# Q/K stacks widened to all 128 partitions, with zero and one filler rows and the row-maximum rows moved

A Trainium2 kernel in raw Bass, reviewed for correctness before it was run.

## The reference

~~~python
import numpy as np
import jax
import jax.numpy as jnp
def _softmax(x, axis=-1):
    return jax.nn.softmax(x, axis=axis)
def _gelu(x):
    return jax.nn.gelu(x, approximate=True)
def _silu(x):
    return jax.nn.silu(x)
def _sigmoid(x):
    return jax.nn.sigmoid(x)
def _layernorm(x, axis=-1, eps=1e-05):
    m = jnp.mean(x, axis=axis, keepdims=True)
    v = jnp.var(x, axis=axis, keepdims=True)
    return (x - m) / jnp.sqrt(v + eps)
def _scatter_add(tgt, idx, src, axis=0):
    return tgt.at[idx].add(src)
def _segment_sum(src, seg, n):
    return jax.ops.segment_sum(src, seg, n)
kernel_name = 'mk_adaln_d1_jaxref_r4_ba4b26'
def setup_inputs(seed: int=0):
    np.random.seed(seed)
    _w = jnp.asarray
    def _L0_attn_setup():
        import jax, jax.numpy as jnp
        import numpy as np
        NUM_HEADS = 16
        key = jax.random.key(seed)
        k1, k2, k3, k4 = jax.random.split(key, 4)
        B, N, D = (4, 512, 256)
        inputs = jax.random.normal(k1, (B, N, D), dtype=jnp.float32)
        w_in = jax.random.normal(k2, (3 * D, D), dtype=jnp.float32) * D ** (-0.5)
        w_out = jax.random.normal(k3, (D, D), dtype=jnp.float32) * D ** (-0.5)
        b_out = jax.random.normal(k4, (D,), dtype=jnp.float32) * 0.02
        return {'inputs': inputs, 'w_in': w_in, 'w_out': w_out, 'b_out': b_out}
    _L0_attn_in = _L0_attn_setup()
    def _L0_ffn_setup():
        import jax, jax.numpy as jnp
        import numpy as np
        DIM = 256
        def _reference_tuple_inner(x, W_r, W_k, W_v, mu_r, mu_k):
            B, T, C = x.shape
            x_prev = jnp.concatenate([jnp.zeros((B, 1, C), x.dtype), x[:, :-1, :]], axis=1)
            xr = mu_r * x + (1.0 - mu_r) * x_prev
            xk = mu_k * x + (1.0 - mu_k) * x_prev
            r = jax.nn.sigmoid(jnp.einsum('btc,dc->btd', xr, W_r))
            k = jnp.einsum('btc,dc->btd', xk, W_k)
            k_act = jnp.square(jax.nn.relu(k))
            out = r * jnp.einsum('btc,dc->btd', k_act, W_v)
            new_state = x[:, -1, :]
            return (out, new_state)
        key = jax.random.key(seed)
        ks = jax.random.split(key, 6)
        B, T, C = (8, 512, DIM)
        x = jax.random.normal(ks[0], (B, T, C), dtype=jnp.float32)
        s = 1.0 / np.sqrt(C)
        W_r = jax.random.uniform(ks[1], (C, C), jnp.float32, -s, s)
        W_k = jax.random.uniform(ks[2], (C, C), jnp.float32, -s, s)
        W_v = jax.random.uniform(ks[3], (C, C), jnp.float32, -s, s)
        mu_r = jax.random.uniform(ks[4], (C,), jnp.float32)
        mu_k = jax.random.uniform(ks[5], (C,), jnp.float32)
        return {'x': x, 'W_r': W_r, 'W_k': W_k, 'W_v': W_v, 'mu_r': mu_r, 'mu_k': mu_k}
    _L0_ffn_in = _L0_ffn_setup()
    _L0_c = _w((lambda *s: np.random.randn(*s).astype(np.float32) * 0.05)(8, 256))
    _L0_wmod = _w((lambda *s: np.random.randn(*s).astype(np.float32) * 0.05)(256, 6 * 256) * 256 ** (-0.5))
    _d = {'L0_attn_inputs': _L0_attn_in['inputs'], 'L0_attn_w_in': _L0_attn_in['w_in'], 'L0_attn_w_out': _L0_attn_in['w_out'], 'L0_attn_b_out': _L0_attn_in['b_out'], 'L0_ffn_W_r': _L0_ffn_in['W_r'], 'L0_ffn_W_k': _L0_ffn_in['W_k'], 'L0_ffn_W_v': _L0_ffn_in['W_v'], 'L0_ffn_mu_r': _L0_ffn_in['mu_r'], 'L0_ffn_mu_k': _L0_ffn_in['mu_k'], 'L0_c': _L0_c, 'L0_wmod': _L0_wmod}
    _x0 = _d['L0_attn_inputs']
    _d['L0_attn_inputs'] = jax.random.normal(jax.random.fold_in(jax.random.key(seed), 1), (8, 1024, 256), dtype=_x0.dtype)
    del _x0
    return _d
def reference(L0_attn_inputs, L0_attn_w_in, L0_attn_w_out, L0_attn_b_out, L0_ffn_W_r, L0_ffn_W_k, L0_ffn_W_v, L0_ffn_mu_r, L0_ffn_mu_k, L0_c, L0_wmod):
    def _L0_attn_ref(inputs, w_in, w_out, b_out):
        import jax, jax.numpy as jnp
        import numpy as np
        NUM_HEADS = 16
        B, N, D = inputs.shape
        H = NUM_HEADS
        Hd = D // H
        qkv = jnp.einsum('bnd,ed->bne', inputs, w_in)
        q, k, v = jnp.split(qkv, 3, axis=-1)
        q = q.reshape(B, N, H, Hd).transpose(0, 2, 1, 3)
        k = k.reshape(B, N, H, Hd).transpose(0, 2, 1, 3)
        v = v.reshape(B, N, H, Hd).transpose(0, 2, 1, 3)
        scores = jnp.einsum('bhqd,bhkd->bhqk', q, k) * Hd ** (-0.5)
        causal = jnp.triu(jnp.ones((N, N), dtype=bool), k=1)
        scores = jnp.where(causal, -jnp.inf, scores)
        attn = jax.nn.softmax(scores, axis=-1)
        out = jnp.einsum('bhqk,bhkd->bhqd', attn, v)
        out = out.transpose(0, 2, 1, 3).reshape(B, N, D)
        return jnp.einsum('bnd,ed->bne', out, w_out) + b_out
    def _L0_ffn_ref(x, W_r, W_k, W_v, mu_r, mu_k):
        import jax, jax.numpy as jnp
        import numpy as np
        DIM = 256
        def _reference_tuple_inner(x, W_r, W_k, W_v, mu_r, mu_k):
            B, T, C = x.shape
            x_prev = jnp.concatenate([jnp.zeros((B, 1, C), x.dtype), x[:, :-1, :]], axis=1)
            xr = mu_r * x + (1.0 - mu_r) * x_prev
            xk = mu_k * x + (1.0 - mu_k) * x_prev
            r = jax.nn.sigmoid(jnp.einsum('btc,dc->btd', xr, W_r))
            k = jnp.einsum('btc,dc->btd', xk, W_k)
            k_act = jnp.square(jax.nn.relu(k))
            out = r * jnp.einsum('btc,dc->btd', k_act, W_v)
            new_state = x[:, -1, :]
            return (out, new_state)
        return _reference_tuple_inner(x, W_r, W_k, W_v, mu_r, mu_k)[0]
    x = L0_attn_inputs
    mod = (_silu(L0_c) @ L0_wmod).reshape(L0_c.shape[0], 6, 1, -1)
    sa, ca, ga, sb, cb, gb = (mod[:, 0], mod[:, 1], mod[:, 2], mod[:, 3], mod[:, 4], mod[:, 5])
    ga = (2 * (ga >= 0) - 1) * jnp.maximum(jnp.abs(ga), 0.25)
    gb = (2 * (gb >= 0) - 1) * jnp.maximum(jnp.abs(gb), 0.25)
    h = _layernorm(x, axis=-1) * (1 + ca) + sa
    x = x + ga * _L0_attn_ref(h, L0_attn_w_in, L0_attn_w_out, L0_attn_b_out)
    h = _layernorm(x, axis=-1) * (1 + cb) + sb
    x = x + gb * _L0_ffn_ref(h, L0_ffn_W_r, L0_ffn_W_k, L0_ffn_W_v, L0_ffn_mu_r, L0_ffn_mu_k)
    return x
_drawn_inputs = setup_inputs
def setup_inputs(seed=0):
    import zlib
    import numpy as np
    out = dict(_drawn_inputs(seed))
    spreads = {}
    factors = {'L0_attn_b_out': 25.454,
     'L0_ffn_W_r': 8.0,
     'L0_ffn_W_k': 3.02,
     'L0_ffn_W_v': 2.769,
     'L0_ffn_mu_r': 8.0,
     'L0_ffn_mu_k': 5.006}
    for name, (base, spread) in spreads.items():
        noise = np.random.default_rng([zlib.crc32(name.encode()), seed]).standard_normal(out[name].shape)
        drawn = base * np.exp(spread * noise) if base else spread * noise
        out[name] = jnp.asarray(drawn.astype(out[name].dtype))
    for name, factor in factors.items():
        out[name] = (out[name] * factor).astype(out[name].dtype)
    return out
~~~

## The kernel before

This version passed the check below.

Parts that the change does not touch are left out, as marked.

~~~python
from contextlib import ExitStack
import concourse.bass as bass
from concourse import mybir
F32 = mybir.dt.float32
F32R = mybir.dt.float32r
BF16 = mybir.dt.bfloat16
I32 = mybir.dt.int32
ALU = mybir.AluOpType
ACT = mybir.ActivationFunctionType
AX_X = mybir.AxisListType.X
P = 128
B, N, D, H = 8, 1024, 256, 16
HD = D // H
KC = D // P
NT = N // P
G = 4
HALF = 512
QT = 256
STEPS = 12
EPS = 1e-5
SCALE = float(HD) ** -0.5
MASKED = -3.0e38
Q_PARTS = (0, 0, 0, 1, 1, 2)
K_PARTS = (0, 1, 2, 0, 1, 0)
ROWS = len(Q_PARTS) * HD
MROWS = 3
FILL = 2 * len(Q_PARTS) * 16
COL_STEPS = [(P * j, HALF, j) for j in range(4)] + [(max(HALF, P * j), N, j) for j in range(NT)]
DIAGONAL = [t for t, (q0, _, j) in enumerate(COL_STEPS) if q0 == P * j]
COL_HEADS = [{1: 4, 2: 2, 3: 1, 4: 1}[(q1 - q0) // P] for q0, q1, _ in COL_STEPS]
COL_FIRST = [sum(G // n for n in COL_HEADS[:t]) for t in range(STEPS + 1)]
COLS = COL_FIRST[STEPS]
MT0_AFTER = 3
def row_units():
    units = []
    for i in range(NT):
        spans = [(0, P * (i + 1))] if i < 4 else [(0, HALF), (HALF, P * (i + 1))]
        for second, (k0, k1) in enumerate(spans):
            width = k1 - k0
            heads = min(G, HALF // width)
            heads = 1 if heads == 3 else heads
            units += [(i, range(h, h + heads), k0, k1, second) for h in range(0, G, heads)]
    return units
ROW_UNITS = row_units()
FIRST_HALF = sum(1 for u in ROW_UNITS if u[0] < 4)
MT0 = FIRST_HALF + MT0_AFTER
ORDER = ROW_UNITS[:MT0] + ["mt0"] + ROW_UNITS[MT0:]
MT1 = len(ORDER)
UNITS = MT1 + 1
PER_STEP = [2, 3, 3, 3, 3, 4, 4, 5, 5, 4, 2, 1]
assert sum(PER_STEP) == len(ORDER)
V_STEPS, QK_STEPS, T_STEPS = (0, 1, 2, 3), (4, 6, 7, 8), (4, 6, 8, 10)
BACK_UNITS = ("out", "norm", "recept", "key", "value")
BACK_STEPS = dict(zip(BACK_UNITS, (2, 5, 9, 10, 13)))
BACK_END = 15
TAIL_LAG = 5
W_QK, W_V, W_O, W_R, W_K, W_F = 0, 1024, 1536, 2048, 2560, 3072
W_ALL = 3584
def build(nc, x, w_in_t, w_out_t, b_out, w_r_t, w_k_t, w_v_t, mu_r, mu_k, c_t, wmod, out):
    x_tiles = x.rearrange("b (t p) c -> b p t c", p=P)
    out_tiles = out.rearrange("b (t p) c -> b p t c", p=P)
    def wait(eng, sem, value):
        if not (isinstance(value, int) and value <= 0):
            eng.wait_ge(sem, value)
    with ExitStack() as ctx:
        def sb(name, shape, dt=F32):
            return ctx.enter_context(nc.sbuf_tensor(name, shape, dt))
        def ps(name, shape, dt=F32):
            return ctx.enter_context(nc.psum_tensor(name, shape, dt))
        def sem(name):
            return ctx.enter_context(nc.semaphore(name))
        passed = {name: sem(f"passed_{name}") for name in ("sp", "pool", "dve")}
        def wait_apart(eng, name, semaphore, value):
            if not (isinstance(value, int) and value <= 0):
                eng.wait_ge(semaphore, value)
                eng.sem_inc(passed[name], 1)
        col_ps = [ps(f"col_ps{i}", [P, HALF]) for i in range(3)]
        row_ps = [ps(f"row_ps{i}", [P, HALF]) for i in range(3)]
        val_ps = ps("val_ps", [P, HALF])
        dense_ps = ps("dense_ps", [P, 2, QT])
        dense_flat = dense_ps[:].rearrange("p a n -> p (a n)")
        w_hi = sb("w_hi", [P, W_ALL], F32R)
        w_lo = sb("w_lo", [P, W_ALL], F32R)
        ident = sb("ident", [P, P])
        ident_bf = sb("ident_bf", [P, P], BF16)
        causal = sb("causal", [P, P], BF16)
        mus = sb("mus", [P, 2, KC])
        neg_half = sb("neg_half", [P, 2])
        mod_t = sb("mod_t", [P, B * 8])
        mod_front = sb("mod_front", [P, 4])
        mod_back = sb("mod_back", [P, 4])
        gates_att = sb("gates_att", [P, 2, D])
        gates_mix = sb("gates_mix", [P, D])
        q_stack = [sb(f"q_stack{i}", [ROWS + MROWS, G, N], BF16) for i in range(2)]
        k_stack = [sb(f"k_stack{i}", [ROWS + MROWS, G, N], BF16) for i in range(2)]
        q_parts = [sb(f"q_part{i}", [P, N], BF16) for i in range(3)]
        k_parts = [sb(f"k_part{i}", [P, N], BF16) for i in range(3)]
        qk_rest = sb("qk_rest", [P, HALF])
        v_ones = sb("v_ones", [P, NT, H, HD, 2])
        weights = sb("weights", [P, 2, G, HALF])
        max_a = sb("max_a", [P, NT, G])
        max_b = sb("max_b", [P, 4, G])
        max_rest = sb("max_rest", [P, 4, G])
        max_parts = [sb(f"max_parts{i}", [P, 4, 3 * G], BF16) for i in range(2)]
        max_rows = [sb(f"max_rows{i}", [3 * G, HALF], BF16) for i in range(2)]
        val_out = [sb(f"val_out{i}", [P, HALF]) for i in range(2)]
        att = sb("att", [P, KC, N])
        sums = [sb(f"sums{i}", [P, G * HALF // 32]) for i in range(2)]
        recips = sb("recips", [P, KC, HALF])
        att_n = sb("att_n", [P, KC, N])
        o_hi = sb("o_hi", [P, KC, QT], F32R)
        o_lo = sb("o_lo", [P, KC, QT], F32R)
        xa = sb("xa", [P, NT, D])
        stats_a = sb("stats_a", [P, 2, 6])
        mv_a = sb("mv_a", [P, 2, 2])
        var_a = sb("var_a", [P, 2])
        rstd_a = sb("rstd_a", [P, 2])
        xn_a = sb("xn_a", [P, 2, D])
        h_full = sb("h_full", [P, KC, QT])
        h_hi = sb("h_hi", [P, KC, N], F32R)
        h_lo = sb("h_lo", [P, KC, N], F32R)
        xq = [sb(f"xq{i}", [P, 2, D]) for i in range(2)]
        gated = sb("gated", [P, 2, D])
        mix_out = sb("mix_out", [P, 2, D])
        stats_c = sb("stats_c", [P, 2, 6])
        mv_c = sb("mv_c", [P, 2, 2])
        var_c = sb("var_c", [P, 2])
        rstd_c = sb("rstd_c", [P, 2])
        xn_c = sb("xn_c", [P, 2, D])
        h2 = [sb(f"h2_{i}", [P, KC, 1 + QT]) for i in range(2)]
        h2_diff = sb("h2_diff", [P, KC, QT])
        mixed = sb("mixed", [P, 2, KC, QT])
# ... lines 133 to 140 left out
        gate_rows = nc.dram_tensor("gate_rows", (B, 3 * D), F32, kind="Internal").ap()
        recip_rows = [nc.dram_tensor(f"recip_rows{i}", (H, HALF), F32, kind="Internal").ap() for i in range(2)]
# ... lines 143 to 302 left out
        BEFORE = {"start": "first", "second": "start", "mid": "second", "last": "mid", "drain": "last"}
# ... lines 304 to 313 left out
        def _(sp):
            sp.dma_start(c_sb.rearrange("p (k b) -> p k b", k=KC),
                         c_t.rearrange("(k p) b -> p k b", p=P)).then_inc(cond_loaded, 16)
            sp.dma_start(wmod_sb, wmod.rearrange("(k p) n -> p k n", p=P)).then_inc(cond_loaded, 16)
            sp.dma_start(xa[:], x_tiles[0:1]).then_inc(xa_in, 16)
            for ap, at, n in ((w_in_t[:, 0:512], W_QK, 512), (w_in_t[:, 512:768], W_V, 256), (w_out_t, W_O, 256),
                              (w_r_t, W_R, 256), (w_k_t, W_K, 256), (w_v_t, W_F, 256)):
                sp.dma_start(w_raw[:, at:at + KC * n].rearrange("p (k n) -> p k n", k=KC),
                             ap.rearrange("(k p) n -> p k n", p=P)).then_inc(w_loaded, 16)
            with nc.allow_non_contiguous_dma("two short columns"):
                sp.dma_start(mus[:, 0, :], mu_r.rearrange("(k p) -> p k", p=P)).then_inc(small_loaded, 16)
                sp.dma_start(mus[:, 1, :], mu_k.rearrange("(k p) -> p k", p=P)).then_inc(small_loaded, 16)
            sp.dma_start(b_rows, b_out.rearrange("(a n) -> a n", a=1).partition_broadcast(B)
                         .rearrange("q a n -> q (a n)")).then_inc(small_loaded, 16)
            def store_gates():
                sp.wait_ge(gates_done, 1)
                sp.dma_start(gate_rows, gate_out.rearrange("p a n -> p (a n)")).then_inc(gate_stored, 16)
                sp.wait_ge(gate_stored, 16)
            def hold(semaphore, value):
                wait_apart(sp, "sp", semaphore, value)
            def fill_stacks(b, s, half, sides):
                buf = s % 2
                hold(cols_ready, exp_index(b, s - 2, COLS if half else COL_FIRST[8]))
                hold(parts_done, b * 8 + (8 * (s // 4) + 4 * (s % 4 // 2) + 2 * (half + 1)))
                lo = 64 * (s % 2)
                cols = slice(HALF * half, HALF * (half + 1))
                for side in sides:
                    stack, parts, which = ((q_stack, q_parts, Q_PARTS), (k_stack, k_parts, K_PARTS))[side]
                    for r, part in enumerate(which):
                        sp.dma_start(stack[buf][HD * r:HD * (r + 1), :, cols],
                                     parts[part][lo:lo + 64, cols]).then_inc(stack_filled[buf][half], 16)
            def place_values(b, s, half):
                hold(val_copied, b * (2 * G) + (2 * s + half + 1))
                cols = slice(HALF * half, HALF * (half + 1))
                sp.dma_start(att[64 * (s % 2):64 * (s % 2) + 64, s // 2, cols],
                             val_out[half][0:P:2, :]).then_inc(att_placed[half], 16)
                sp.dma_start(sums[half][32 * s:32 * s + 32, :],
                             val_out[half][1:P:32, :]).then_inc(att_placed[half], 16)
            def spread_recips(b, half):
                hold(recip_done, b * 2 + (half + 1))
                sp.dma_start(recip_rows[half].rearrange("h n -> (h n)").rearrange("(p n) -> p n", p=P),
                             sums[half][:]).then_inc(recip_stored[half], 16)
                hold(recip_stored[half], b * 16 + 16)
                hold(att_done, b * 2 + half)
                for c in range(KC):
                    rows = recip_rows[half][8 * c:8 * c + 1, :]
                    sp.dma_start(recips[:, c, :], bass.AP(tensor=rows.tensor, offset=rows.offset,
                                                          ap=[[HALF, 8], [0, HD], [1, HALF]])
                                 ).then_inc(recip_in[half], 16)
            def load_residual(b, s):
                if isinstance(b, int) and b == B:
                    hold(val_done, val_index(b, 0, 0) - 1)
                    sp.dma_start(xq_tail[s], x_tiles[b - 1, :, 2 * s:2 * s + 2, :]).then_inc(xq_tail_in[s], 16)
                else:
                    hold(out_stored[s % 2], (b * 2 + (s // 2 - 2)) * 16)
                    sp.dma_start(xq[s % 2][:], x_tiles[bass.ds(b - 1, 1), :, 2 * s:2 * s + 2, :]
                                 ).then_inc(xq_in[s % 2], 16)
            def load_gates(b):
                hold(x1_done, quarters(b, 0))
                sp.dma_start(gates_att[:].rearrange("p a n -> p (a n)"),
                             gate_rows[bass.ds(b - 1, 1), 0:2 * D].partition_broadcast(P)).then_inc(gates_att_in, 16)
            def load_mix_gate(b):
                hold(out_done, quarters(b, 0))
                sp.dma_start(gates_mix[:], gate_rows[bass.ds(b - 1, 1), 2 * D:3 * D].partition_broadcast(P)
                             ).then_inc(gates_mix_in, 16)
            def body(b, kind):
                for s in range(1 if kind == "drain" else G):
                    if has_rows(kind, s):
                        fill_stacks(b, s + 1, 1, (0,))
                        if kind == "first":
                            store_gates()
                    if backs(kind) and s == 0:
                        load_gates(b)
                    if backs(kind):
                        for quarter in range(G) if kind == "drain" else [s]:
                            load_residual(b, quarter)
                    if has_late(kind, s):
                        if s == 1:
                            hold(att_done, b * 2)
                        if s == 0:
                            place_values(b - 1, G - 1, 1)
                        else:
                            place_values(b, s - 1, 1)
                    if fronts(kind) and attends(kind) and s == 0:
                        hold(xn_a_done, b * 4 + 4)
                        sp.dma_start(xa[:], x_tiles[bass.ds(b + 1, 1)]).then_inc(xa_in, 16)
                    if attends(kind):
                        hold(max_done, unit_index(b, s - 1, MT1) + 1)
                        for part in range(3):
                            sp.dma_start(q_stack[s % 2][ROWS + part:ROWS + part + 1, :, HALF:N],
                                         max_rows[1][G * part:G * part + G, :]).then_inc(max_placed[1], 16)
                        if has_rows(kind, s):
                            fill_stacks(b, s + 1, 1, (1,))
                    if backs(kind) and s == 0:
                        load_mix_gate(b)
                        spread_recips(b - 1, 1)
                    if attends(kind):
                        if s == 0:
                            hold(att_done, b * 2 - 1)
                        place_values(b, s, 0)
                    if has_rows(kind, s):
                        hold(max_done, unit_index(b, s, MT0) + 1)
                        for part in range(3):
                            sp.dma_start(q_stack[(s + 1) % 2][ROWS + part:ROWS + part + 1, :, 0:HALF],
                                         max_rows[0][G * part:G * part + G, :]).then_inc(max_placed[0], 16)
                    if fronts(kind) if s >= 2 else attends(kind):
                        fill_stacks(b, s + 2, 0, (0,) if kind == "first" and s == 2 else (0, 1))
                    if attends(kind) and s == G - 1:
                        spread_recips(b, 0)
            pipeline(nc.sync, body)
            for i in range(2):
                sp.wait_ge(out_stored[i], 16 * 2 * (B - 1))
            sp.wait_ge(out_stored_tail, 16 * G)
        @block.gpsimd
        def _(pool):
            nc.gpsimd.memset(ident[:], 0.0)
            nc.gpsimd.memset(ident_bf[:], 0.0)
            nc.gpsimd.memset(causal[:], 0.0)
            nc.gpsimd.memset(neg_half[:], -0.5).then_inc(consts_zero, 1)
            pool.wait_ge(consts_zero, 1)
            for t in (ident, ident_bf):
                nc.gpsimd.affine_select(out=t[:], in_=t[:], compare_op=ALU.not_equal, fill=1.0, base=0,
                                        pattern=[[-1, P]], channel_multiplier=1)
            nc.gpsimd.affine_select(out=causal[:], in_=causal[:], compare_op=ALU.is_ge, fill=MASKED, base=0,
                                    pattern=[[-1, P]], channel_multiplier=1).then_inc(consts_done, 1)
            pool.wait_ge(consts_done, 1)
            def fill_ones():
                pool.wait_ge(setup_done, 3)
                nc.gpsimd.memset(v_ones[:], 1.0).then_inc(ones_done, 1)
                pool.wait_ge(ones_done, 1)
            def rstd(var, mv, out_t, mv_done, var_done, rstd_done, count):
                wait_apart(pool, "pool", mv_done, count)
                nc.gpsimd.tensor_scalar(var[:], mv[:, :, 1], EPS, None, ALU.add).then_inc(var_done, 1)
                pool.wait_ge(var_done, count)
                nc.gpsimd.tensor_tensor(out_t[:], var[:], neg_half[:], ALU.pow).then_inc(rstd_done, 1)
            def select(b, s, t):
                wait_apart(pool, "pool", exp_done, exp_index(b, s, COL_FIRST[t + 1]))
                w = weights[:, t % 2, :, 0:P]
                nc.gpsimd.affine_select(out=w, in_=w, compare_op=ALU.is_ge, fill=0.0, base=0,
                                        pattern=[[0, G], [1, P]], channel_multiplier=-1).then_inc(sel_done, 1)
            def front(b, kind, s, t):
                unit = front_unit(b, kind, s, t - 1)
                if unit and unit[0] == "qk":
                    _, k, count = unit
                    side = (q_parts, k_parts)[k % 2]
                    cols = slice(HALF * (k % 4 // 2), HALF * (k % 4 // 2 + 1))
                    wait_apart(pool, "pool", free["qk"], count)
                    nc.gpsimd.tensor_copy(side[1][:, cols], qk_rest[:]).then_inc(part2_done, 1)
                    pool.wait_ge(part2_done, count)
                    nc.gpsimd.tensor_tensor(side[2][:, cols], qk_rest[:], side[1][:, cols],
                                            ALU.subtract).then_inc(parts_done, 1)
                if unit and unit[0] == "transposed":
                    _, k, count = unit
                    cols = slice(QT * k, QT * (k + 1))
                    pool.wait_ge(free["transposed"], count)
                    nc.gpsimd.tensor_tensor(h_lo[:, :, cols], h_full[:], h_hi[:, :, cols].bitcast(F32),
                                            ALU.subtract).then_inc(h_lo_done, 1)
                if s == 1 and fronts(kind) and t + 2 in T_STEPS:
                    k = T_STEPS.index(t + 2)
                    rstd(var_a, mv_a, rstd_a, mv_a_done, var_a_done, rstd_a_done, b * 4 + (4 + k + 1))
            def back(b, s, u):
# ... lines 475 to 477 left out
                if u == 1:
# ... lines 479 to 484 left out
                    gb = gates_att[:, 1:2, :].broadcast_to([P, 2, D])
                    nc.gpsimd.tensor_tensor(xr, xr, gb, ALU.add).then_inc(xb_done, 1)
                    pool.wait_ge(o_hi_done, q + 1)
                    nc.gpsimd.tensor_tensor(o_lo[:], att_n[:, :, QT * s:QT * (s + 1)], o_hi[:].bitcast(F32),
                                            ALU.subtract).then_inc(o_lo_done, 1)
                if u == 4:
                    rstd(var_c, mv_c, rstd_c, mv_c_done, var_c_done, rstd_c_done, q + 1)
                if u == 6:
                    now, before = h2[s % 2], h2[1 - s % 2]
                    wait_apart(pool, "pool", mixed_done, q * 2)
                    if s == 0:
                        nc.gpsimd.memset(now[:, :, 0:1], 0.0).then_inc(prev_col_done, 1)
                    else:
                        nc.gpsimd.tensor_copy(now[:, :, 0:1], before[:, :, QT:QT + 1]).then_inc(prev_col_done, 1)
                    pool.wait_ge(prev_col_done, q + 1)
                    pool.wait_ge(free["norm"], q + 1)
                    nc.gpsimd.tensor_tensor(h2_diff[:], now[:, :, 1:1 + QT], now[:, :, 0:QT],
                                            ALU.subtract).then_inc(diff_done, 1)
                if u == 8:
                    wait(pool, ready["key"], q)
                    for m in range(2):
                        pool.wait_ge(mix_hi_done, q * 2 + (m + 1))
                        nc.gpsimd.tensor_tensor(mix_lo[:, m], mixed[:, m], mix_hi[:, m].bitcast(F32),
                                                ALU.subtract).then_inc(mix_lo_done, 1)
                if u == 11:
                    pool.wait_ge(k_hi_done, q + 1)
                    nc.gpsimd.tensor_tensor(k_lo[:], k_sq[:], k_hi[:].bitcast(F32), ALU.subtract
                                            ).then_inc(k_lo_done, 1)
                if u == 14:
# ... lines 514 to 516 left out
                    gh = gates_mix[:].rearrange("p (a n) -> p a n", a=1).broadcast_to([P, 2, D])
                    nc.gpsimd.tensor_tensor(mix_out[:], mix_out[:], gh, ALU.mult).then_inc(scaled_done, 1)
                    pool.wait_ge(scaled_done, q + 1)
                    nc.gpsimd.tensor_tensor(xr, xr, mix_out[:], ALU.add).then_inc(out_done, 1)
                    pool.wait_ge(out_done, q + 1)
                    nc.gpsimd.dma_start(out_tiles[bass.ds(b - 1, 1), :, 2 * s:2 * s + 2, :], xr
                                        ).then_inc(out_stored_tail if tail else out_stored[s % 2], 16)
            def body(b, kind):
                for s, t, at in timeline(b, kind):
# ... lines 526 to 528 left out
                    for item in at:
                        back(*item)
            pipeline(nc.gpsimd, body, fill_ones)
        @block.scalar
        def _(act):
# ... lines 534 to 538 left out
            def fill_first_keys():
                for half in range(2):
                    act.wait_ge(parts_done, 2 * (half + 1))
                    cols = slice(HALF * half, HALF * (half + 1))
                    for r, part in enumerate(K_PARTS):
                        nc.scalar.dma_start(k_stack[0][HD * r:HD * (r + 1), :, cols],
                                            k_parts[part][0:64, cols]).then_inc(stack_filled[0][half], 16)
            def exps(b, s, t, c):
                q0, q1, _ = COL_STEPS[t]
# ... lines 548 to 560 left out
            def front(b, kind, s, t):
# ... lines 562 to 573 left out
                if name == "qk":
# ... lines 575 to 578 left out
                    side, half = (q_parts, k_parts)[k % 2], k % 4 // 2
                    nc.scalar.activation(side[0][:, HALF * half:HALF * (half + 1)], dense_flat, ACT.Copy
                                         ).then_inc(part1_done, 1)
                if name == "transposed":
# ... lines 583 to 608 left out
                    wait(act, ready["key"], q)
                    for m in range(2):
                        act.wait_ge(mixed_done, q * 2 + (m + 1))
                        nc.scalar.activation(mix_hi[:, m], mixed[:, m], ACT.Copy).then_inc(mix_hi_done, 1)
                if u == 10:
                    act.wait_ge(ready["recept"], q + 1)
                    wait(act, free["value"], q)
                    nc.scalar.activation(recept[:], dense_ps[:], ACT.Tanh, scale=0.5).then_inc(free["recept"], 1)
                if u == 11:
                    act.wait_ge(ready["key"], q + 1)
                    nc.scalar.activation(k_relu[:], dense_ps[:], ACT.Relu).then_inc(free["key"], 1)
                    act.wait_ge(free["key"], q + 1)
                    wait(act, ready["value"], q)
                    nc.scalar.activation(k_sq[:], k_relu[:], ACT.Square)
                    nc.scalar.activation(k_hi[:], k_relu[:], ACT.Square).then_inc(k_hi_done, 1)
            def body(b, kind):
                for s, t, at in timeline(b, kind):
                    units = range(COL_FIRST[t], COL_FIRST[t + 1]) if attends(kind) else ()
                    for c in units[:len(units) // 2]:
                        exps(b, s, t, c)
                    for item in at:
                        back(*item)
                    for c in units[len(units) // 2:]:
                        exps(b, s, t, c)
                    if t == 0 and has_late(kind, s):
                        copy_values(*((b - 1, G - 1) if s == 0 else (b, s - 1)), 1)
                    if t == 4 and attends(kind):
                        copy_values(b, s, 0)
                    front(b, kind, s, t)
            pipeline(nc.scalar, body, fill_first_keys)
        @block.vector
        def _(dve):
            dve.wait_ge(tanh_done, 1)
            nc.vector.scalar_tensor_tensor(c_silu, c_tanh, 1.0, c_sb, ALU.add, ALU.mult).then_inc(setup_chain, 1)
            dve.wait_ge(setup_chain, 1)
            nc.vector.tensor_scalar(c_silu, c_silu, 0.5, None, ALU.mult).then_inc(silu_done, 1)
            for i in range(2):
                nc.vector.memset(k_stack[i][ROWS:ROWS + MROWS, :, :], 1.0)
            dve.wait_ge(w_hi_done, 1)
            nc.vector.tensor_tensor(w_lo[:], w_raw, w_hi[:].bitcast(F32), ALU.subtract).then_inc(setup_done, 1)
            dve.wait_ge(mod_ready, 1)
            gate_in = dense_flat[0:B, :]
            nc.vector.tensor_copy(gate_val, gate_in).then_inc(setup_done, 1)
            mods = mod_t[:].rearrange("p (b i) -> p b i", i=8)
            nc.vector.tensor_copy(mods, col_ps[0][:, 0:8 * B].rearrange("p (i b) -> p b i", b=B)
                                  ).then_inc(setup_chain, 1)
            dve.wait_ge(setup_chain, 2)
            for i in (2, 6):
                last = nc.vector.tensor_scalar(mods[:, :, i:i + 2], mods[:, :, i:i + 2], 1.0, None, ALU.add)
            last.then_inc(setup_done, 1)
            dve.wait_ge(setup_done, 3)
            def gates():
                nc.vector.tensor_scalar(gate_abs, gate_val, -1.0, None, ALU.mult).then_inc(setup_chain, 1)
                nc.vector.tensor_scalar(gate_sgn, gate_val, 0.0, 2.0, ALU.is_ge, ALU.mult).then_inc(setup_chain, 1)
                dve.wait_ge(setup_chain, 4)
                nc.vector.tensor_tensor(gate_abs, gate_abs, gate_val, ALU.max).then_inc(setup_chain, 1)
                dve.wait_ge(setup_chain, 5)
                nc.vector.tensor_scalar(gate_abs, gate_abs, 0.25, None, ALU.max).then_inc(setup_chain, 1)
                nc.vector.tensor_scalar(gate_sgn, gate_sgn, -1.0, None, ALU.add).then_inc(setup_chain, 1)
                dve.wait_ge(setup_chain, 7)
                nc.vector.tensor_tensor(gate_val, gate_abs, gate_sgn, ALU.mult).then_inc(setup_chain, 1)
                dve.wait_ge(setup_chain, 8)
                dve.wait_ge(small_loaded, 48)
                nc.vector.tensor_copy(gate_out[:, 0, :], gate_val[:, 0:D])
                nc.vector.tensor_tensor(gate_out[:, 1, :], gate_val[:, 0:D], b_rows, ALU.mult)
                nc.vector.tensor_scalar(gate_out[:, 2, :], gate_val[:, D:2 * D], 0.5, None, ALU.mult
                                        ).then_inc(gates_done, 1)
            def maximum(b, s, u):
                at = unit_index(b, s, u)
                bank = row_ps[bank_of(UNITS * ((s + 1) % G) + u, UNITS * G)[0]]
                dve.wait_ge(rows_ready, at + 1)
                if u == MT1 or ORDER[u] == "mt0":
                    half = int(u == MT1)
                    wait(dve, max_placed[half], (b * G + (s + 1)) * 48)
                    nc.vector.tensor_copy(max_rows[half][:], bank[:].bitcast(BF16)[0:3 * G, 0:HALF]
                                          ).then_inc(max_done, 1)
                    return
                i, heads, k0, k1, second = ORDER[u]
                dest = (max_b[:, i - 4] if second else max_a[:, i])[:, heads[0]:heads[-1] + 1]
                nc.vector.reduce_max(dest, bank[:, 0:len(heads) * (k1 - k0)].rearrange(
                    "p (h k) -> p h k", h=len(heads)), AX_X).then_inc(max_done, 1)
                if u == FIRST_HALF - 1:
# ... lines 691 to 741 left out
            def rest_of_qk(b, kind, s, t):
                unit = front_unit(b, kind, s, t)
                if unit and unit[0] == "qk":
# ... lines 745 to 748 left out
                    nc.vector.tensor_tensor(qk_rest[:], dense_flat,
                                            side[0][:, HALF * half:HALF * (half + 1)],
                                            ALU.subtract).then_inc(free["qk"], 1)
            def reciprocals(b, half):
                dve.wait_ge(att_placed[half], b * (32 * G) + 32 * G)
                nc.vector.reciprocal(sums[half][:], sums[half][:]).then_inc(recip_done, 1)
            def back(b, s, u):
                q = quarters(b, s)
                xr = residual(b, s)
                if u == 0 and s < 2:
                    dve.wait_ge(recip_in[s], b * 32)
                    wait(dve, o_lo_done, quarters(b, 0) - (2 if s == 0 else 0))
                    cols = slice(HALF * s, HALF * (s + 1))
                    nc.vector.tensor_tensor(att_n[:, :, cols], att[:, :, cols], recips[:], ALU.mult
                                            ).then_inc(att_done, 1)
# ... lines 764 to 815 left out
        def _(pe):
# ... lines 817 to 828 left out
            pe.wait_ge(setup_done, 3)
            def score_columns(b, s, t, c):
                q0, q1, j = COL_STEPS[t]
                n = COL_HEADS[t]
                if c in (0, COL_FIRST[4]):
                    pe.wait_ge(max_placed[t // 4], b * (48 * G) + 48 * (s + 1))
                bank, ago = bank_of(COLS * s + c, COLS * G)
                wait(pe, exp_done, exp_index(b, s, c) + (1 - ago))
                for i in range(n):
                    h = (c - COL_FIRST[t]) * n + i
                    last = nc.tensor.matmul(col_ps[bank][:, i * (q1 - q0):(i + 1) * (q1 - q0)],
                                            k_stack[s % 2][:, h, P * j:P * (j + 1)],
                                            q_stack[s % 2][:, h, q0:q1], start=(i == 0), stop=(i == n - 1),
                                            skip_group_check=True)
                last.then_inc(cols_ready, 1)
            def row_unit(b, s, u):
                at = unit_index(b, s, u)
                number, ago = bank_of(UNITS * ((s + 1) % G) + u, UNITS * G)
                bank = row_ps[number]
                if u in (0, FIRST_HALF):
                    pe.wait_ge(stack_filled[(s + 1) % 2][int(u > 0)], (b * 2 + ((s + 1) // 2 + 1)) * FILL)
                wait(pe, max_done, at + (1 - ago))
                if u == MT1 or ORDER[u] == "mt0":
                    half = int(u == MT1)
                    pe.wait_ge(max_split, b * (2 * G) + (2 * (s + 1) + half + 1))
                    for i in range(4):
                        last = nc.tensor.transpose(bank[:].bitcast(BF16)[0:3 * G, P * i:P * (i + 1)],
                                                   max_parts[half][:, i, :], ident_bf[:])
                    last.then_inc(rows_ready, 1)
                    return
                i, heads, k0, k1, _ = ORDER[u]
                width = k1 - k0
                stack = (s + 1) % 2
                diagonal = k1 == P * (i + 1)
                for n, h in enumerate(heads):
                    end = n == len(heads) - 1
                    last = nc.tensor.matmul(bank[:, n * width:(n + 1) * width],
                                            q_stack[stack][0:ROWS, h, P * i:P * (i + 1)],
                                            k_stack[stack][0:ROWS, h, k0:k1],
                                            start=(n == 0), stop=(end and not diagonal), skip_group_check=True)
                    if diagonal:
                        last = nc.tensor.matmul(bank[:, (n + 1) * width - P:(n + 1) * width], ident_bf[:],
                                                causal[:], start=False, stop=end, skip_group_check=True)
                last.then_inc(rows_ready, 1)
            def values(b, s, t):
                q0, q1, j = COL_STEPS[t]
                base = 0 if t < 4 else HALF
                if t in DIAGONAL:
                    pe.wait_ge(sel_done, b * (8 * G) + (8 * s + DIAGONAL.index(t) + 1))
                else:
                    pe.wait_ge(exp_done, exp_index(b, s, COL_FIRST[t + 1]))
                if t in (0, 4):
                    wait(pe, val_copied, b * (2 * G) + (2 * s + t // 4))
                if s == 0 and t in (0, 2, 8):
                    pe.wait_ge(free["v"], b * 4 + {0: 1, 2: 2, 8: 4}[t])
                for h in range(G):
                    last = nc.tensor.matmul(val_ps[32 * h:32 * h + 32, q0 - base:q1 - base],
                                            v_ones[:, j, G * s + h].rearrange("p d a -> p (d a)"),
                                            weights[:, t % 2, h, 0:q1 - q0],
                                            start=(j == 0), stop=(q0 == P * j and q1 == q0 + P),
                                            skip_group_check=True)
                last.then_inc(val_done, 1)
            def product(dst, a_hi, a_lo, b_hi, b_lo):
                for c in range(KC):
                    nc.tensor.matmul(dst, a_hi(c), b_hi(c), start=(c == 0), stop=False)
                    nc.tensor.matmul(dst, a_hi(c), b_lo(c), start=False, stop=False)
                    last = nc.tensor.matmul(dst, a_lo(c), b_hi(c), start=False, stop=(c == KC - 1))
                return last
            def w(part, at, n, lo=0, hi=None):
                return lambda c: part[:, at + c * n + lo:at + c * n + (n if hi is None else hi)]
            def qk_unit(chunk, k):
                side, half = k % 2, k // 2
                at = D * side + P * chunk
                cols = slice(HALF * half, HALF * (half + 1))
                return product(dense_flat, w(w_hi, W_QK, 512, at, at + P), w(w_lo, W_QK, 512, at, at + P),
                               lambda c: h_hi[:, c, cols], lambda c: h_lo[:, c, cols])
# ... lines 905 to 996 left out
def kernel(**inputs):
# ... lines 998 to 1016 left out
    args = [nc.dram_tensor(f"in_{n}", a.shape, F32, kind="ExternalInput").ap() for n, a in arrays.items()]
    out = nc.dram_tensor("out", (B, N, D), F32, kind="ExternalOutput").ap()
# ... lines 1019 to 1022 left out
~~~

## The change

The bf16 stacks that hold the split Q and K parts grow from 99 rows to the full 128 partitions, so that score matmuls contract over nearly the whole array height. The three rows that carry the parts of the row maximum move to the last three partitions, starting at `MAX_AT`. The rows between are zero on the query side and one on the key side, so they add nothing to either the row scores or the column scores. The row-score matmuls contract over everything below `MAX_AT`, and the column-score matmuls over all 128 rows.

~~~diff
--- before.py
+++ after.py
@@ -23,8 +23,9 @@
 Q_PARTS = (0, 0, 0, 1, 1, 2)
 K_PARTS = (0, 1, 2, 0, 1, 0)
 ROWS = len(Q_PARTS) * HD
 MROWS = 3
+MAX_AT = P - MROWS
 FILL = 2 * len(Q_PARTS) * 16
 COL_STEPS = [(P * j, HALF, j) for j in range(4)] + [(max(HALF, P * j), N, j) for j in range(NT)]
 DIAGONAL = [t for t, (q0, _, j) in enumerate(COL_STEPS) if q0 == P * j]
 COL_HEADS = [{1: 4, 2: 2, 3: 1, 4: 1}[(q1 - q0) // P] for q0, q1, _ in COL_STEPS]
@@ -90,10 +91,10 @@
         mod_front = sb("mod_front", [P, 4])
         mod_back = sb("mod_back", [P, 4])
         gates_att = sb("gates_att", [P, 2, D])
         gates_mix = sb("gates_mix", [P, D])
-        q_stack = [sb(f"q_stack{i}", [ROWS + MROWS, G, N], BF16) for i in range(2)]
-        k_stack = [sb(f"k_stack{i}", [ROWS + MROWS, G, N], BF16) for i in range(2)]
+        q_stack = [sb(f"q_stack{i}", [P, G, N], BF16) for i in range(2)]
+        k_stack = [sb(f"k_stack{i}", [P, G, N], BF16) for i in range(2)]
         q_parts = [sb(f"q_part{i}", [P, N], BF16) for i in range(3)]
         k_parts = [sb(f"k_part{i}", [P, N], BF16) for i in range(3)]
         qk_rest = sb("qk_rest", [P, HALF])
         v_ones = sb("v_ones", [P, NT, H, HD, 2])
@@ -399,9 +400,9 @@
                         sp.dma_start(xa[:], x_tiles[bass.ds(b + 1, 1)]).then_inc(xa_in, 16)
                     if attends(kind):
                         hold(max_done, unit_index(b, s - 1, MT1) + 1)
                         for part in range(3):
-                            sp.dma_start(q_stack[s % 2][ROWS + part:ROWS + part + 1, :, HALF:N],
+                            sp.dma_start(q_stack[s % 2][MAX_AT + part:MAX_AT + part + 1, :, HALF:N],
                                          max_rows[1][G * part:G * part + G, :]).then_inc(max_placed[1], 16)
                         if has_rows(kind, s):
                             fill_stacks(b, s + 1, 1, (1,))
                     if backs(kind) and s == 0:
@@ -413,9 +414,9 @@
                         place_values(b, s, 0)
                     if has_rows(kind, s):
                         hold(max_done, unit_index(b, s, MT0) + 1)
                         for part in range(3):
-                            sp.dma_start(q_stack[(s + 1) % 2][ROWS + part:ROWS + part + 1, :, 0:HALF],
+                            sp.dma_start(q_stack[(s + 1) % 2][MAX_AT + part:MAX_AT + part + 1, :, 0:HALF],
                                          max_rows[0][G * part:G * part + G, :]).then_inc(max_placed[0], 16)
                     if fronts(kind) if s >= 2 else attends(kind):
                         fill_stacks(b, s + 2, 0, (0,) if kind == "first" and s == 2 else (0, 1))
                     if attends(kind) and s == G - 1:
@@ -428,8 +429,10 @@
         def _(pool):
             nc.gpsimd.memset(ident[:], 0.0)
             nc.gpsimd.memset(ident_bf[:], 0.0)
             nc.gpsimd.memset(causal[:], 0.0)
+            for stack in q_stack:
+                nc.gpsimd.memset(stack[:], 0.0)
             nc.gpsimd.memset(neg_half[:], -0.5).then_inc(consts_zero, 1)
             pool.wait_ge(consts_zero, 1)
             for t in (ident, ident_bf):
                 nc.gpsimd.affine_select(out=t[:], in_=t[:], compare_op=ALU.not_equal, fill=1.0, base=0,
@@ -642,9 +645,9 @@
             nc.vector.scalar_tensor_tensor(c_silu, c_tanh, 1.0, c_sb, ALU.add, ALU.mult).then_inc(setup_chain, 1)
             dve.wait_ge(setup_chain, 1)
             nc.vector.tensor_scalar(c_silu, c_silu, 0.5, None, ALU.mult).then_inc(silu_done, 1)
             for i in range(2):
-                nc.vector.memset(k_stack[i][ROWS:ROWS + MROWS, :, :], 1.0)
+                nc.vector.memset(k_stack[i][ROWS:P, :, :], 1.0)
             dve.wait_ge(w_hi_done, 1)
             nc.vector.tensor_tensor(w_lo[:], w_raw, w_hi[:].bitcast(F32), ALU.subtract).then_inc(setup_done, 1)
             dve.wait_ge(mod_ready, 1)
             gate_in = dense_flat[0:B, :]
@@ -862,10 +865,10 @@
                 diagonal = k1 == P * (i + 1)
                 for n, h in enumerate(heads):
                     end = n == len(heads) - 1
                     last = nc.tensor.matmul(bank[:, n * width:(n + 1) * width],
-                                            q_stack[stack][0:ROWS, h, P * i:P * (i + 1)],
-                                            k_stack[stack][0:ROWS, h, k0:k1],
+                                            q_stack[stack][0:MAX_AT, h, P * i:P * (i + 1)],
+                                            k_stack[stack][0:MAX_AT, h, k0:k1],
                                             start=(n == 0), stop=(end and not diagonal), skip_group_check=True)
                     if diagonal:
                         last = nc.tensor.matmul(bank[:, (n + 1) * width - P:(n + 1) * width], ident_bf[:],
                                                 causal[:], start=False, stop=end, skip_group_check=True)
~~~

## The check

The check is the build for the chip, then a run in the instruction-level simulator with its race detector on. The run must end, and the outputs must be finite and agree with the reference within bounds. The ways it can end:

A. it passes
B. a data race: two accesses to the same memory (SBUF, PSUM or DRAM) that nothing orders, a PSUM bank conflict among them
C. a semaphore race: a wait that different increments can meet, or an increment or clear that is not ordered with a wait and can change what the wait sees
D. deadlock or hang: instructions wait on each other for ever, whether the build finds the cycle, the simulator stops, or the run times out
E. NaN or inf turns up in an output or on the way
F. wrong values: finite, but they differ from the reference by more than the check allows
G. a read of memory that was never written or still holds another tile's data, or an access out of bounds
H. the build refuses the kernel: no space, an operand or instruction that the hardware rules do not allow, or a check of the builder such as low-precision accumulation
I. the chip stops the program with an error

## The review, before the run

**Algebra of the new rows.** `ROWS` is 96 and `MAX_AT` is 125. Query rows 96..124 are 0.0 and key rows 96..127 are 1.0. In `row_unit` the slice `0:MAX_AT` adds 29 products of 0·1, so the scores stay the same. In `score_columns` the `[:]` operands now cover 128 rows. Rows 125..127 give the three maximum parts times 1, exactly as rows 96..98 did before. Both operands of each matmul use the same row range, so no row meets the wrong partner.

**Uninitialised reads.** `row_unit` now reads rows that it never read before, so this comes next.
- Query side: `for stack in q_stack: nc.gpsimd.memset(stack[:], 0.0)` covers both buffers, all heads and all columns.
- Key side: `memset(k_stack[i][ROWS:P, :, :], 1.0)` covers 96..127 of both buffers. Rows 0..95 come from `fill_stacks` and `fill_first_keys` as before.
- Rows 125..127 are read only by `score_columns`, which still waits on `max_placed`.

**Pool memset against the SP fills (place of least trust).** The new memsets carry no semaphore and write rows 0..95 and 125..127, which DMAs later overwrite.
- They precede the `neg_half` memset that raises `consts_zero`, and Pool waits on that. The three older memsets, `ident`, `ident_bf` and `causal`, already rely on this pattern.
- The earliest query fills come in the "first" body at b = -1. `fill_stacks(b, 4, 0, ...)` holds `parts_done` at -8 + 8 + 0 + 2 = 2. `fill_stacks(b, 5, 0, ...)` also holds 2, and `fill_stacks(b, 4, 1, ...)` holds 4.
- All of these are positive, so `wait_apart` does not skip them. In the code shown, Pool alone raises `parts_done`, in `front`, after the memsets. The chain is memset, `consts_zero`, `parts_done`, SP wait, DMA.
- The first maximum rows wait on `max_done`. That follows a reduction of PE results, which follow `stack_filled`, which follows those fills.

**Pool memset against PE reads.** PE waits on `stack_filled` before units 0 and `FIRST_HALF`. Those DMAs were issued after SP, or ScalarE in `fill_first_keys`, saw `parts_done`, so the zero rows are ordered too.

**DVE memset against PE reads.** The ones precede the DVE instructions that raise `setup_done`, and PE does `pe.wait_ge(setup_done, 3)`. The first reader is now a row unit rather than a column score, but it still comes after that wait.

**Overlap in steady state.** Row units read partitions 0..124 while the maximum DMAs write 125..127 of the same buffer. These are disjoint, as 0..95 and 96..98 were. The key memset (96..127) is disjoint from the key fills (0..95). Rows 96..124 are never written again, so there is no new write-after-read. Reuse of the maximum rows against older column scores is guarded by the same holds as before.

**Semaphore counts.** No increment or wait value changes. Each maximum placement is still three DMAs of 16, which is 48, and `FILL` still counts six DMAs per side.

**Space.** A 99-partition tensor already reserved its bytes on all partitions, so each stack stays at 8 KiB per partition. The total was close to full and does not move.

**Operand rules.** The DVE memset starts at partition 96 with 32 partitions. Matmul operands start at partition 0 with K = 125 or 128, and K = 99 was accepted before. DMAs into partitions 125..127 have the same shapes as before. The Pool bf16 memset has a precedent in `ident_bf`.

**Aliased setup buffers.** `w_raw`, `wmod_sb`, `gate_val` and similar names look like views of other buffers, in lines not shown. A 128-partition view could not have fitted in a 99-row stack. An 8-partition gate view could, and the new query memset would then race with it. The wait of `fill_ones` on `setup_done` points to `v_ones`, and the `val_done` hold before `xq_tail` points to a buffer that the value matmuls read, so this risk is small.

**Numerics.** The added products are exact zeros on finite ones, and the precision split is untouched.

Chances: A 93%, B 3%, C 0.5%, D 0.5%, E 0.5%, F 1%, G 0.5%, H 0.8%, I 0.2%.

Forecast: A

## The result

The version passed the check. It also gave the right result on a Trainium2 chip.

## An earlier try

An earlier version of this change failed with a data race:

~~~text
RaceCondition: Serialization hazard (Pool instruction with Q7 core 6 writing SBUF partitions 96-111 then Pool instruction with Q7 core 0 writing SBUF partitions 96-111): the earlier instruction is Pool instruction #7 and engine Pool is only synchronized with Pool instructions through #4 when the current instruction issues; two Q7 cores both reading, or both writing, the same 16 SBUF partitions at the same time can corrupt data and hang the Pool engine (seen on trn2 hardware). Make the Pool engine wait for the earlier instruction's completion before it issues the current one.
Earlier instruction:
I-1198 :  PL Memset out=[dt.bfloat16@causal_set:[[128, 128], [1, 128]]] mode=Const constant=0 
Current instruction:
I-1199 :  PL Memset out=[dt.bfloat16@q_stack0_set+393216:[[4096, 32], [1, 4096]]] mode=Const constant=0 
~~~

From that version to this one:

~~~diff
--- before.py
+++ after.py
@@ -425,19 +425,19 @@
             for i in range(2):
                 sp.wait_ge(out_stored[i], 16 * 2 * (B - 1))
             sp.wait_ge(out_stored_tail, 16 * G)
         @block.gpsimd
         def _(pool):
             nc.gpsimd.memset(ident[:], 0.0)
             nc.gpsimd.memset(ident_bf[:], 0.0)
             nc.gpsimd.memset(causal[:], 0.0)
             for stack in q_stack:
-                nc.gpsimd.memset(stack[ROWS:P, :, :], 0.0)
+                nc.gpsimd.memset(stack[:], 0.0)
             nc.gpsimd.memset(neg_half[:], -0.5).then_inc(consts_zero, 1)
             pool.wait_ge(consts_zero, 1)
             for t in (ident, ident_bf):
                 nc.gpsimd.affine_select(out=t[:], in_=t[:], compare_op=ALU.not_equal, fill=1.0, base=0,
                                         pattern=[[-1, P]], channel_multiplier=1)
             nc.gpsimd.affine_select(out=causal[:], in_=causal[:], compare_op=ALU.is_ge, fill=MASKED, base=0,
                                     pattern=[[-1, P]], channel_multiplier=1).then_inc(consts_done, 1)
             pool.wait_ge(consts_done, 1)
             def fill_ones():
~~~

## Which parts matter

Each of these was run through the same check:

- the change without its part at lines 403 to 403 (from `sp.dma_start(q_stack[s % 2][ROWS + part:ROWS + part + 1, :, HALF:N],`) of the kernel before: passed the check
- the change without its part at lines 417 to 417 (from `sp.dma_start(q_stack[(s + 1) % 2][ROWS + part:ROWS + part + 1, :, 0:HA`) of the kernel before: passed the check
- the change without its part at lines 646 to 867 (from `nc.vector.memset(k_stack[i][ROWS:ROWS + MROWS, :, :], 1.0)`) of the kernel before: read memory that it had not written, or went out of bounds ("RuntimeError: Attempt to read data for sbuf tensor k_stack0 (id: 20) accessed memory that's partially uninitialized")

## Why

The change makes matmuls read SBUF rows that nothing read before. Those rows must be written, hold neutral values, and be ordered ahead of their readers and later writers.

**Values.** `row_unit` contracts over `0:MAX_AT`, which is 125 rows. Query rows 96..124 are 0.0 and key rows 96..124 are 1.0, so the 29 extra products are exact zeros. `score_columns` takes every partition (`[:, h, ...]`), now 128 rows. It adds the same zeros, then the three maximum parts at 125..127 times one.

**Written rows.** The widened `nc.vector.memset(k_stack[i][ROWS:P, :, :], 1.0)` is needed. The run without the part at lines 646 to 867 put both that memset and the `row_unit` slices back. It failed with `Attempt to read data for sbuf tensor k_stack0 (id: 20) accessed memory that's partially uninitialized`. In that version `row_unit` reads only `0:ROWS`, all filled. The reader that reaches key rows 99..127 is therefore `score_columns`.

**Pool against Pool.** This place decided between the earlier try and this version. The earlier try zeroed `stack[ROWS:P, :, :]`. The tool reported core 6 writing partitions 96-111 for the `causal` memset, then core 0 writing the same partitions for `q_stack0`. So an instruction of 32 partitions starting at 96 had core 0 on 96-111, where a full-height one has core 6. The two memsets touch different tensors; the hazard goes by the 16 partitions, not the bytes. The GPSIMD page of the Trainium skill says that consecutive Pool instructions are no barrier between the cores. Nothing waited between the two memsets, and the tool saw synchronisation only through #4.

`nc.gpsimd.memset(stack[:], 0.0)` starts at partition 0 and covers all 128. Each core then stays on its own 16 partitions across all six opening memsets. The single increment on `neg_half` also covers the earlier ones, since that memset comes after them on Pool and completes only when all eight cores are done. Keeping the narrow memset and adding a wait was not run.

**Pool against the SP fills.** The wider memset also writes rows 0..95 and 125..127, which DMAs overwrite later. Pool passes `pool.wait_ge(consts_zero, 1)` before `front`, where it raises `parts_done`. SP holds a positive `parts_done` value before its first query fill. The maximum rows come later still, behind `max_done`. Had the zeroing followed those fills, it would have erased Q parts.

**The moved maximum rows.** Leaving out the move at line 403 or at line 417, one at a time, still passed. The old place, 96..98, is zeroed and also meets key rows of one, so the column scores are unchanged. `row_unit` would then add an old maximum left in that buffer. It is the same for every key of one query and head, so it only offsets the computed maximum. Softmax cancels an offset of that kind. This explanation is a reading of the code, and the lines that split the maximum are left out. Both moves left out together was not run.

The evidence does not settle how large that offset becomes, or whether 125 or 128 rows are faster than 96 or 99.

## On a chip

The result was also right on a Trainium2 chip, but nothing shown says how many runs that was or whether timing varied. By the tool message, two Q7 cores writing the same 16 partitions at the same time can corrupt data and hang the Pool engine. The ordering argument for the opening memsets therefore rests on that message, the GPSIMD page of the Trainium skill and the code, more than on the good result.

## The review in hindsight

The forecast was right. The steps that carried it hold: zero times one in the filler rows, full coverage by both memsets, and the chain memset, `consts_zero`, `parts_done`, SP wait, DMA.

There is one real gap. The review named the Pool memset against the SP fills as the place of least trust, and weighed that memset also against PE and possible aliased setup views. Of Pool against Pool it said that `ident`, `ident_bf` and `causal` "already rely on this pattern", and that the bf16 memset "has a precedent in `ident_bf`". It did not ask which Q7 core writes which partitions. The precedent holds here because `stack[:]` starts at partition 0 and spans all 128, as those memsets do. With `stack[ROWS:P, :, :]` the rest of the review would read almost the same, and the result is a race.

"The total was close to full" also stands: the printed SBUF declarations alone add up to about 189 KiB per partition, and the SBUF page of the Trainium skill gives about 208 KiB usable. The conclusion that space does not grow stands too.

## What to carry to other kernels

When Pool instructions follow one another with no wait, compare their start partitions and partition counts, even if they write different tensors. A start away from partition 0 can put another Q7 core on the same 16 partitions; use the full height if nothing has yet filled the other rows and their later writers are ordered after it, or wait for the earlier instruction's completion. When a contraction is widened, find the initial write of every new row on both operands, since zeros on one side do not excuse unwritten rows on the other.
